# A change to a kernel

A Trainium2 kernel in Tile for eight cores. Each change is traced through the code before it is run; then its result is given, and at the end why.

## The inputs

From the reference program:

~~~python
kernel_name = 'mk_hybrid_d1_jaxref_r8_bd0821'
~~~

The reference program's inputs, by name, type and shape, before any split over the cores:

~~~text
L0_attn_a_x: bfloat16 [8, 256, 512]
L0_attn_a_w_qkv: bfloat16 [512, 768]
L0_attn_a_w_o: bfloat16 [512, 512]
L0_attn_b_wq: bfloat16 [512, 512]
L0_attn_b_wk: bfloat16 [512, 128]
L0_attn_b_wv: bfloat16 [512, 128]
L0_attn_b_wo: bfloat16 [512, 512]
L0_ffn_gate_w: bfloat16 [8, 512]
L0_ffn_base_w: bfloat16 [512, 512]
L0_ffn_base_b: bfloat16 [512]
L0_ffn_lora_A: bfloat16 [8, 16, 512]
L0_ffn_lora_B: bfloat16 [8, 512, 16]
~~~

## The kernel

This version passes the check below.

~~~python
import contextlib
import ml_dtypes
import numpy as np
import concourse.bass as bass
import concourse.tile as tile
from concourse import mybir
from concourse.libnrt import PhysicalAddress, get_dma_mask_from_physical, logical_to_physical_core_id
F32 = mybir.dt.float32
BF16 = mybir.dt.bfloat16
U32 = mybir.dt.uint32
I32 = mybir.dt.int32
ALU = mybir.AluOpType
AX = mybir.AxisListType
ACTF = mybir.ActivationFunctionType
P = 128
EPS = 1e-5
SAFE = 60
PAST = -1.6e38
def input_shard_spec():
    return {"L0_attn_a_x": (("core_a", "core_b", "hbm"), None, None)}
def _tables():
    i = np.arange(8, dtype=np.float64)
    inv = 1.0 / 10000.0 ** (2.0 * i / 16.0)
    ang = np.arange(256, dtype=np.float64)[None, :] * inv[:, None]
    cos, sin = np.cos(ang), np.sin(ang)
    p = np.arange(P)
    j, odd = (p % 16) // 2, p % 2
    tcos = cos[j]
    tsin = sin[j] * np.where(odd, 1.0, -1.0)[:, None]
    return tcos, tsin
def kernel(tc, ins, outs):
    nc = tc.nc
    out = outs[0]
    x_in = ins["L0_attn_a_x"]
    tcos, tsin = _tables()
    bf = ml_dtypes.bfloat16
    eye = np.eye(P)
    cst = np.zeros((P, 2 * P + 256 + 8), bf)
    cst[:, 0:P] = eye
    cst[:, P:2 * P] = eye[np.arange(P) ^ 1]
    cst[:, 2 * P:2 * P + 256] = tcos
    cst[:, 2 * P + 256:] = (np.arange(P)[:, None] // 16) == np.arange(8)[None, :]
    cstf = np.zeros((P, 264), np.float32)
    cstf[:, 0:256] = tsin
    cstf[:, 256:] = np.arange(8)
    cst_d = nc.inline_tensor(cst, name="cst_bf")
    cstf_d = nc.inline_tensor(cstf, name="cst_f32")
    with (
        tc.sbuf_pool(name="const", bufs=1) as cp,
        tc.sbuf_pool(name="work", bufs=2) as wp,
        tc.sbuf_pool(name="probs", bufs=6) as pp,
        tc.sbuf_pool(name="slow", bufs=1) as slow,
        tc.psum_pool(name="ps_s", bufs=3) as ps_s,
        tc.psum_pool(name="ps_m", bufs=1) as ps_m,
        tc.psum_pool(name="ps_o", bufs=1) as ps_o,
    ):
        nc.scalar.preload_act_table_set("natural_log_exp_and_others")
        pid = nc.sync.partition_id()
        every = [cp.tile([P, 7, n], BF16, name=f"every{i}") for i, n in enumerate((512, 256, 256))]
        warm = cp.tile([P, 512], BF16, name="warm")
        nc.vector.memset(warm[:], 0.0)
        ones = cp.tile([P, P], BF16, name="ones")
        nc.gpsimd.memset(ones[:], 1.0)
        ones_f = cp.tile([P, P], F32, name="ones_f")
        nc.gpsimd.memset(ones_f[:], 1.0)
        avg = cp.tile([P, P], BF16, name="avg")
        nc.gpsimd.memset(avg[:], -1.0 / 512)
        eps_t = cp.tile([P, 1], F32, name="eps_t")
        nc.gpsimd.memset(eps_t[:], EPS)
        xt = []
        for t in range(2):
            x_t = cp.tile([P, 512], BF16, name=f"x{t}")
            nc.sync.dma_start(out=x_t[:], in_=x_in[0, t * P:(t + 1) * P, :])
            xt.append(x_t)
        cb = cp.tile([P, 2 * P + 264], BF16, name="cb")
        cf = cp.tile([P, 264], F32, name="cf")
        wqkv_a = cp.tile([P, 4, 768], BF16, name="wqkv_a")
        wv = ins["L0_attn_a_w_qkv"].rearrange("(k p) n -> p k n", p=P)
        nc.scalar.dma_start(out=cb[:], in_=cst_d[:])
        nc.scalar.dma_start(out=wqkv_a[:, :, 0:512], in_=wv[:, :, 0:512])
        nc.sync.dma_start(out=wqkv_a[:, :, 512:768], in_=wv[:, :, 512:768])
        nc.sync.dma_start(out=cf[:], in_=cstf_d[:])
        ident, swap = cb[:, 0:P], cb[:, P:2 * P]
        tcs, mask8 = cb[:, 2 * P:2 * P + 256], cb[:, 2 * P + 256:]
        tsn = cf[:, 0:256]
        bw = cp.tile([P, 4, 512], BF16, name="bw")
        nc.sync.dma_start(out=bw[:], in_=ins["L0_ffn_base_w"].rearrange("(k p) n -> p k n", p=P))
        la = cp.tile([P, 512], BF16, name="la")
        nc.sync.dma_start(out=la[:], in_=ins["L0_ffn_lora_A"].rearrange("e r d -> (e r) d"))
        gw = cp.tile([8, 512], BF16, name="gw")
        nc.sync.dma_start(out=gw[:], in_=ins["L0_ffn_gate_w"][:, :])
        wo_a = cp.tile([P, 4, 512], BF16, name="wo_a")
        nc.sync.dma_start(out=wo_a[:], in_=ins["L0_attn_a_w_o"].rearrange("(k p) n -> p k n", p=P))
        lb = cp.tile([P, 4, 8, 16], BF16, name="lb")
        for k in range(4):
            nc.sync.dma_start(
                out=lb[:, k], in_=ins["L0_ffn_lora_B"][:, k * P:(k + 1) * P, :].rearrange("e p r -> p e r")
            )
        bias = cp.tile([P, 512], BF16, name="bias")
        nc.sync.dma_start(out=bias[:], in_=ins["L0_ffn_base_b"][:].partition_broadcast(P))
        wqkv_b = cp.tile([P, 4, 768], BF16, name="wqkv_b")
        for nm, lo, hi in (("wk", 512, 640), ("wv", 640, 768), ("wq", 0, 512)):
            nc.sync.dma_start(
                out=wqkv_b[:, :, lo:hi], in_=ins["L0_attn_b_" + nm].rearrange("(k p) n -> p k n", p=P)
            )
        wo_b = cp.tile([P, 4, 512], BF16, name="wo_b")
        nc.sync.dma_start(out=wo_b[:], in_=ins["L0_attn_b_wo"].rearrange("(k p) n -> p k n", p=P))
        wps = ps_s.tile([P, 512], F32, name="s")
        for i in range(12):
            nc.tensor.matmul(out=wps[:], lhsT=warm[:, 0:P], rhs=warm[:], start=True, stop=True)
        tri = cp.tile([P, P], BF16, name="tri")
        nc.gpsimd.memset(tri[:], 1.0)
        nc.gpsimd.affine_select(
            out=tri[:], in_=tri[:], pattern=[[1, P]], compare_op=ALU.is_ge, fill=0.0, base=0, channel_multiplier=-1
        )
        mfull = cp.tile([P, 8, P], BF16, name="mfull")
        kz, va = {}, {}
        for L in "ab":
            for t in range(2):
                kz[L, t] = cp.tile([P, 8, P], BF16, name=f"kz_{L}{t}")
                va[L, t] = cp.tile([P, 8, 17], BF16, name=f"va_{L}{t}")
                nc.gpsimd.memset(va[L, t][:], 1.0)
        nc.gpsimd.tensor_copy(out=mfull[:], in_=mask8.unsqueeze(2).to_broadcast([P, 8, P]))
        wq, wsb = {}, {"a": wqkv_a, "b": wqkv_b}
        def prep_w(L, engs):
            wq[L] = cp.tile([P, 4, 4, 8, 16], BF16, name=f"wq_{L}")
            for k in range(4):
                src = wsb[L][:, k, 0:512].rearrange("p (g r d) -> p r g d", g=8, r=4)
                engs[k](wq[L][:, k], src)
        def minus_mean(w):
            n = w.shape[2]
            pm = ps_m.tile([P, n], F32, name="m1", bufs=2)
            for k in range(4):
                nc.tensor.matmul(out=pm[:], lhsT=avg[:], rhs=w[:, k], start=k == 0, stop=k == 3)
            nm_ = wp.tile([P, n], BF16, name="wmean")
            cp_v(nm_[:], pm[:])
            return nm_
        def cp_v(o, i):
            return nc.vector.tensor_copy(out=o, in_=i)
        def cp_s(o, i):
            return nc.scalar.copy(out=o, in_=i)
        def keep_warm(n, rhs, lhs=None):
            ps = ps_s.tile([P, 512], F32, name="s")
            for _ in range(n):
                nc.tensor.matmul(out=ps[:], lhsT=ident if lhs is None else lhs, rhs=rhs, start=True, stop=True)
        def rstd(var_ap, mul):
            lv = wp.tile([P, 1], F32, name="lv")
            nc.scalar.activation(out=lv[:], in_=var_ap, func=ACTF.Ln, bias=eps_t[:], scale=mul)
            rs = wp.tile([P, 1], F32, name="rs")
            nc.scalar.activation(out=rs[:], in_=lv[:], func=ACTF.Exp, scale=-0.5)
            return rs
        def transpose4(src, t, nm, ev):
            pt = ps_m.tile([P, 4, P], BF16, name=f"m{t}", bufs=2)
            for k in range(4):
                nc.tensor.transpose(out=pt[:, k, :], in_=src[:, k * P:(k + 1) * P], identity=ident)
            dst = wp.tile([P, 4, P], BF16, name=nm)
            last["T", t] = ev(dst[:], pt[:])
            return dst
        q, last = {}, {}
        def neg_mean(sm):
            nm_ = wp.tile([P, 1], F32, name="nmean")
            nc.vector.tensor_scalar(out=nm_[:], in0=sm[:], scalar1=-1.0 / 512, scalar2=None, op0=ALU.mult)
            return nm_
        def inv_std(x_ap, nm_=None):
            sq = wp.tile([P, 512], F32, name="sq")
            ss = wp.tile([P, 1], F32, name="ss")
            nc.scalar.activation(
                out=sq[:], in_=x_ap, func=ACTF.Square, bias=0.0 if nm_ is None else nm_[:], accum_out=ss[:]
            )
            return rstd(ss[:], 1.0 / 512)
        def variance(x_ap):
            st = wp.tile([P, 6], F32, name="bnst")
            nc.vector.bn_stats(out=st[:], in_=x_ap)
            mv = wp.tile([P, 2], F32, name="bnmv")
            nc.vector.bn_aggr(out=mv[:], in_=st[:])
            return mv
        def project(L, t, x_ap, sm=None):
            ts_ = slice(t * P, (t + 1) * P)
            tc_, tn_, rs = tcs[:, ts_], tsn[:, ts_], None
            xn = wp.tile([P, 512], BF16, name=f"xn{t}")
            if sm is None:
                mv = variance(x_ap)
                ra = rstd(mv[:, 1:2], 1.0)
                nc.vector.tensor_scalar(
                    out=xn[:], in0=x_ap, scalar1=mv[:, 0:1], scalar2=ra[:], op0=ALU.subtract, op1=ALU.mult
                )
            else:
                nm_ = neg_mean(sm)
                nc.vector.tensor_scalar(out=xn[:], in0=x_ap, scalar1=nm_[:], scalar2=None, op0=ALU.add)
                rs = inv_std(xn[:])
            yield 2.5
            xT = transpose4(xn, t, f"xT{t}", cp_v)
            w = wsb[L]
            pk = ps_m.tile([P, 3, P], F32, name=f"m{t}", bufs=2)
            for k in range(4):
                nc.tensor.matmul(
                    out=pk[:, 0, :], lhsT=w[:, k, 512:640], rhs=xT[:, k, :], start=k == 0, stop=k == 3
                )
            kb = wp.tile([P, P], BF16, name="kb")
            cp_s(kb[:], pk[:, 0, :])
            if rs is not None:
                dg = wp.tile([P, P], F32, name="dg")
                nc.vector.tensor_scalar(out=dg[:], in0=ident, scalar1=rs[:], scalar2=None, op0=ALU.mult)
                nc.tensor.matmul(out=pk[:, 2, :], lhsT=ones_f[:], rhs=dg[:], start=True, stop=True)
                tc_t = wp.tile([P, P], BF16, name="tc_t")
                nc.vector.tensor_tensor(out=tc_t[:], in0=pk[:, 2, :], in1=tc_, op=ALU.mult)
                tn_t = wp.tile([P, P], F32, name="tn_t")
                nc.vector.tensor_tensor(out=tn_t[:], in0=pk[:, 2, :], in1=tn_, op=ALU.mult)
                tc_, tn_ = tc_t[:], tn_t[:]
            yield 1.0
            pq = ps_m.tile([P, 4, P], F32, name=f"m{t}", bufs=2)
            for r in range(4):
                for k in range(4):
                    lhs = wq[L][:, k, r].rearrange("p g d -> p (g d)")
                    last["q" + L, t] = nc.tensor.matmul(
                        out=pq[:, r, :], lhsT=lhs, rhs=xT[:, k, :], start=k == 0, stop=k == 3
                    )
            qb = wp.tile([P, 4, P], BF16, name="qb")
            cp_s(qb[:], pq[:])
            nc.tensor.matmul(out=pk[:, 1, :], lhsT=swap, rhs=kb[:], start=True, stop=True)
            k1 = wp.tile([P, P], BF16, name="k1")
            nc.vector.tensor_tensor(out=k1[:], in0=kb[:], in1=tc_, op=ALU.mult)
            k2 = wp.tile([P, P], BF16, name="k2")
            nc.vector.tensor_tensor(out=k2[:], in0=pk[:, 1, :], in1=tn_, op=ALU.mult)
            kr = wp.tile([P, P], BF16, name="kr")
            nc.vector.tensor_tensor(out=kr[:], in0=k1[:], in1=k2[:], op=ALU.add)
            def kzh(h):
                sl = slice(4 * h, 4 * h + 4)
                nc.vector.tensor_tensor(
                    out=kz[L, t][:, sl], in0=kr[:].unsqueeze(1).to_broadcast([P, 4, P]), in1=mfull[:, sl],
                    op=ALU.mult,
                )
            kzh(0)
            yield 1.5
            ps = ps_m.tile([P, 4, P], F32, name=f"m{t}", bufs=2)
            nc.tensor.matmul(
                out=ps[:].rearrange("p r q -> p (r q)"), lhsT=swap, rhs=qb[:].rearrange("p r q -> p (r q)"),
                start=True, stop=True,
            )
            q1 = wp.tile([P, 4, P], BF16, name="q1")
            nc.vector.tensor_tensor(
                out=q1[:], in0=qb[:], in1=tc_.unsqueeze(1).to_broadcast([P, 4, P]), op=ALU.mult
            )
            q2 = wp.tile([P, 4, P], BF16, name="q2")
            nc.vector.tensor_tensor(
                out=q2[:], in0=ps[:], in1=tn_.unsqueeze(1).to_broadcast([P, 4, P]), op=ALU.mult
            )
            q[L, t] = cp.tile([P, 4, P], BF16, name=f"q_{L}{t}")
            last[L, t] = nc.vector.tensor_tensor(out=q[L, t][:], in0=q1[:], in1=q2[:], op=ALU.add)
            yield 1.0
            pv = ps_m.tile([P, P], F32, name=f"m{t}", bufs=2)
            for k in range(4):
                nc.tensor.matmul(out=pv[:], lhsT=xT[:, k, :], rhs=w[:, k, 640:768], start=k == 0, stop=k == 3)
            nc.scalar.activation(
                out=va[L, t][:, :, 0:16], in_=pv[:].rearrange("p (g d) -> p g d", d=16), func=ACTF.Copy,
                scale=1.0 if rs is None else rs[:],
            )
            kzh(1)
            yield 0.5
        def attention(L, t, res, wo, nm):
            on = wp.tile([P, 512], BF16, name="on")
            yield "lock"
            def probs(hf, s):
                pbs = {}
                for kt in ((1, 0) if t else (0,)):
                    ps = ps_s.tile([P, 512], F32, name="s")
                    nc.tensor.matmul(
                        out=ps[:], lhsT=kz[L, kt][:, hf * 4 + s, :],
                        rhs=q[L, t][:].rearrange("p r q -> p (r q)"), start=True, stop=True,
                    )
                    pb = pp.tile([P, 4, P], BF16, name=f"pb{t}", bufs=5 + 3 * t)
                    nc.scalar.activation(
                        out=pb[:].rearrange("p r q -> p (r q)"), in_=ps[:], func=ACTF.Exp, scale=0.25
                    )
                    if kt == t and t == 0 and s % 2 and L == "a":
                        nc.vector.tensor_tensor(
                            out=pb[:], in0=pb[:], in1=tri[:].unsqueeze(1).to_broadcast([P, 4, P]), op=ALU.mult
                        )
                    elif kt == t:
                        nc.gpsimd.affine_select(
                            out=pb[:], in_=pb[:], pattern=[[0, 4], [1, P]], compare_op=ALU.is_ge, fill=0.0,
                            base=0, channel_multiplier=-1,
                        )
                    pbs[kt] = pb
                return pbs
            units = [(hf, s) for hf in range(2) for s in range(4)]
            ahead = 3 - t
            made = [probs(*u) for u in units[:ahead]]
            yield 0.5 * (1 + t) * ahead
            for i, (hf, s) in enumerate(units):
                if i + ahead < 8:
                    made.append(probs(*units[i + ahead]))
                if s == 0:
                    po = ps_o.tile([P, 16, 17], F32, name="o")
                for r in range(4):
                    for kt in range(1 + t):
                        nc.tensor.matmul(
                            out=po[:, s * 4 + r, :], lhsT=made[i][kt][:, r, :],
                            rhs=va[L, kt][:, hf * 4 + s, :], start=kt == 0, stop=kt == t,
                        )
                if t == 0 and L == "b" and 2 <= i < 6:
                    keep_warm(1, made[i][0][:].rearrange("p r q -> p (r q)"))
                yield 0.5 * (1 + t)
                if i == 4:
                    pr = ps_m.tile([P, 512], F32, name=f"m{t}", bufs=2)
                    out_half(on, t, 0, wo, pr)
                if s == 3:
                    rd = rden[:, "ab".index(L), t, hf]
                    nc.vector.reciprocal(out=rd, in_=po[:, :, 16])
                    nc.vector.tensor_tensor(
                        out=on[:, hf * 256:(hf + 1) * 256].rearrange("p (h d) -> p h d", d=16),
                        in0=po[:, :, 0:16], in1=rd.unsqueeze(2).to_broadcast([P, 16, 16]), op=ALU.mult,
                    )
                    yield 1.0
            out_half(on, t, 1, wo, pr, t == 1)
            yield "unlock"
            return (yield from residual(pr, t, res, nm))
        def out_half(on, t, hf, wo, pr, warm_up=False):
            pt = ps_m.tile([P, 2, P], BF16, name=f"m{t}", bufs=2)
            for j in range(2):
                k = 2 * hf + j
                nc.tensor.transpose(out=pt[:, j, :], in_=on[:, k * P:(k + 1) * P], identity=ident)
            if warm_up:
                keep_warm(2, on[:])
            oT = wp.tile([P, 2, P], BF16, name=f"oT{t}")
            (cp_s if t and hf else cp_v)(oT[:], pt[:])
            for j in range(2):
                k = 2 * hf + j
                nc.tensor.matmul(out=pr[:], lhsT=oT[:, j, :], rhs=wo[:, k, :], start=k == 0, stop=k == 3)
        def residual(pr, t, res, nm):
            xh = cp.tile([P, 512], BF16, name=nm)
            sm = wp.tile([P, 1], F32, name="sm")
            last["sum", t] = nc.vector.scalar_tensor_tensor(
                out=xh[:], in0=pr[:], scalar=1.0, in1=res, op0=ALU.mult, op1=ALU.add, accum_out=sm[:]
            )
            if t:
                rs = inv_std(xh[:], neg_mean(sm))
            else:
                rs = rstd(variance(xh[:])[:, 1:2], 1.0)
            yield 1.5
            return xh, rs, pr, res
        def attention_max(L, t, res, wo, nm):
            on = wp.tile([P, 512], BF16, name="on")
            for g in range(8):
                sc = slow.tile([P, 4, 2, P], F32, name="sc")
                for kt in range(1 + t):
                    ps = ps_s.tile([P, 4, P], F32, name="s")
                    for r in range(4):
                        nc.tensor.matmul(
                            out=ps[:, r, :], lhsT=q[L, t][:, r, :], rhs=kz[L, kt][:, g, :], start=True, stop=True
                        )
                    nc.vector.tensor_copy(out=sc[:, :, kt, :], in_=ps[:])
                nc.gpsimd.affine_select(
                    out=sc[:, :, t, :], in_=sc[:, :, t, :], pattern=[[0, 4], [-1, P]], compare_op=ALU.is_ge,
                    fill=-3.0e38, base=0, channel_multiplier=1,
                )
                mx = slow.tile([P, 4], F32, name="smax")
                nc.vector.tensor_reduce(
                    out=mx[:], in_=sc[:, :, 0:1 + t, :].rearrange("p r a b -> p r (a b)"), axis=AX.X, op=ALU.max
                )
                nc.vector.tensor_scalar(out=mx[:], in0=mx[:], scalar1=-0.25, scalar2=None, op0=ALU.mult)
                pb = slow.tile([P, 4, 2, P], BF16, name="spb")
                for r in range(4):
                    nc.scalar.activation(
                        out=pb[:, r, 0:1 + t, :], in_=sc[:, r, 0:1 + t, :], func=ACTF.Exp, scale=0.25,
                        bias=mx[:, r:r + 1],
                    )
                pT = slow.tile([P, 2, 4, P], BF16, name="spT")
                for kt in range(1 + t):
                    pt = ps_m.tile([P, 4, P], BF16, name=f"m{t}", bufs=2)
                    for r in range(4):
                        nc.tensor.transpose(out=pt[:, r, :], in_=pb[:, r, kt, :], identity=ident)
                    nc.vector.tensor_copy(out=pT[:, kt], in_=pt[:])
                po = ps_o.tile([P, 4, 17], F32, name="o")
                for r in range(4):
                    for kt in range(1 + t):
                        nc.tensor.matmul(
                            out=po[:, r, :], lhsT=pT[:, kt, r, :], rhs=va[L, kt][:, g, :], start=kt == 0, stop=kt == t
                        )
                rd = slow.tile([P, 4], F32, name="srd")
                nc.vector.reciprocal(out=rd[:], in_=po[:, :, 16])
                nc.vector.tensor_tensor(
                    out=on[:, g * 64:(g + 1) * 64].rearrange("p (h d) -> p h d", d=16),
                    in0=po[:, :, 0:16], in1=rd[:].unsqueeze(2).to_broadcast([P, 4, 16]), op=ALU.mult,
                )
            pr = ps_m.tile([P, 512], F32, name=f"m{t}", bufs=2)
            for hf in range(2):
                out_half(on, t, hf, wo, pr)
            return finished(residual(pr, t, res, nm))
        def finished(gen):
            while True:
                try:
                    next(gen)
                except StopIteration as stop:
                    return stop.value
        lls, tops = [], []
        for t in range(2):
            lls.append(cp.tile([P, 14], F32, name=f"ll{t}"))
            nc.vector.memset(lls[t][:, 8:14], PAST)
            tops.append(cp.tile([P, 8], F32, name=f"top{t}"))
            nc.vector.memset(tops[t][:, 2:8], PAST)
        rden = cp.tile([P, 2, 2, 2, 16], F32, name="rden")
        bwT = cp.tile([P, 4, 512], BF16, name="bwT")
        agT = cp.tile([P, 4, 136], BF16, name="agT")
        lbT = cp.tile([P, 512], BF16, name="lbT")
        def base_weights():
            for k in range(4):
                pt = ps_s.tile([P, 4, P], BF16, name="s")
                for o in range(4):
                    nc.tensor.transpose(out=pt[:, o, :], in_=bw[:, o, k * P:(k + 1) * P], identity=ident)
                cp_s(bwT[:, k, :], pt[:].rearrange("p o q -> p (o q)"))
        def ffn_weights():
            def tr4(srcs, n=P, idn=ident):
                pt = ps_m.tile([P, 4, n], BF16, name="m1", bufs=2)
                for o in range(4):
                    nc.tensor.transpose(out=pt[:, o, :], in_=srcs(o), identity=idn)
                return pt
            pt = tr4(lambda k: la[:, k * P:(k + 1) * P])
            cp_v(agT[:, :, 0:128], pt[:])
            yield 0.25
            pt = tr4(lambda k: gw[:, k * P:(k + 1) * P], 8, ident[0:8, 0:8])
            cp_v(agT[:, :, 128:136], pt[:])
            nw = minus_mean(agT)
            nc.vector.tensor_tensor(
                out=agT[:], in0=agT[:], in1=nw[:].unsqueeze(1).to_broadcast([P, 4, 136]), op=ALU.add
            )
            nw = minus_mean(bwT)
            nc.vector.tensor_tensor(
                out=bwT[:], in0=bwT[:], in1=nw[:].unsqueeze(1).to_broadcast([P, 4, 512]), op=ALU.add
            )
            yield 0.25
            pt = tr4(lambda k: lb[:, k].rearrange("p e r -> p (e r)"))
            nc.vector.tensor_scalar(
                out=lbT[:], in0=pt[:].rearrange("p o q -> p (o q)"), scalar1=2.0, scalar2=None, op0=ALU.mult
            )
            yield 0.25
        def ffn(xh, rs, po, res, t, nm, cols=None, give_way=False):
            ev = cp_s if t and cols else cp_v
            xT = transpose4(xh, t, f"xT{t}", cp_v)
            moved = last["T", t]
            xf = wp.tile([P, 512], F32, name=f"xf{t}")
            with tc.issue_after(moved.ins):
                nc.vector.tensor_tensor(out=xf[:], in0=po[:], in1=res, op=ALU.add)
            xb = wp.tile([P, 512], F32, name=f"xb{t}")
            for h in range(2):
                hs = slice(256 * h, 256 * h + 256)
                nc.gpsimd.tensor_tensor(out=xb[:, hs], in0=xf[:, hs], in1=bias[:, hs], op=ALU.add)
            if t and cols:
                keep_warm(3, xh[:])
            yield 2.0
            pl = ps_m.tile([P, 136], F32, name=f"m{t}", bufs=2)
            for k in range(4):
                nc.tensor.matmul(out=pl[:], lhsT=xT[:, k, :], rhs=agT[:, k, :], start=k == 0, stop=k == 3)
            ll, top = lls[t], tops[t]
            yield 1.0
            lg = pl[:, 128:136]
            mx = wp.tile([P, 8], F32, name="mx")
            nc.vector.max(out=mx[:], in_=lg)
            cp_v(ll[:, 0:8], lg)
            df = wp.tile([P, 8], F32, name="df")
            nc.vector.tensor_scalar(out=df[:], in0=lg, scalar1=mx[:, 0:1], scalar2=None, op0=ALU.subtract)
            cp_v(top[:, 0:2], mx[:, 0:2])
            ex = wp.tile([P, 8], F32, name="ex")
            nc.scalar.activation(out=ex[:], in_=df[:], func=ACTF.Exp, scale=rs[:])
            mr = wp.tile([P, 14], F32, name="mr")
            nc.vector.match_replace(
                out=mr[:], in_to_replace=top[:], in_values=ll[:], imm_value=2 * PAST
            )
            wf = wp.tile([P, 8], F32, name="wf")
            den = wp.tile([P, 1], F32, name="den")
            nc.vector.scalar_tensor_tensor(
                out=wf[:], in0=mr[:, 0:8], scalar=1.5 * PAST, in1=ex[:], op0=ALU.is_le, op1=ALU.mult, accum_out=den[:]
            )
            nc.vector.reciprocal(out=den[:], in_=den[:])
            lw = wp.tile([P, P], BF16, name="lw")
            nc.vector.scalar_tensor_tensor(
                out=lw[:].rearrange("p (e r) -> p e r", r=16),
                in0=pl[:, 0:128].rearrange("p (e r) -> p e r", r=16), scalar=den[:],
                in1=wf[:].unsqueeze(2).to_broadcast([P, 8, 16]), op0=ALU.mult, op1=ALU.mult,
            )
            yield 1.0
            pr = ps_m.tile([P, 512], F32, name=f"m{t}", bufs=2)
            for k in range(4):
                nc.tensor.matmul(out=pr[:], lhsT=xT[:, k, :], rhs=bwT[:, k, :], start=k == 0, stop=False)
            yield 0.5
            pw = ps_m.tile([P, P], BF16, name=f"m{t}", bufs=2)
            nc.tensor.transpose(out=pw[:], in_=lw[:], identity=ident)
            lwT = wp.tile([P, P], BF16, name="lwT")
            ev(lwT[:], pw[:])
            nc.tensor.matmul(out=pr[:], lhsT=lwT[:], rhs=lbT[:], start=False, stop=True)
            if t and not cols:
                keep_warm(4 * t, lbT[:], lwT[:])
            def finish(lo, hi, o, sm):
                return nc.vector.scalar_tensor_tensor(
                    out=o, in0=pr[:, lo:hi], scalar=rs[:], in1=xb[:, lo:hi], op0=ALU.mult, op1=ALU.add, accum_out=sm
                )
            if cols is None:
                xo = cp.tile([P, 512], F32, name=nm)
                sm = wp.tile([P, 1], F32, name="sm")
                finish(0, 512, xo[:], sm[:])
                yield 2.0
                return xo, sm
            while give_way and ("sum", 1) not in last:
                yield 0.5
            with tc.issue_after(last["sum", 1].ins) if give_way else contextlib.nullcontext():
                for lo, hi in cols:
                    x4[t, lo] = cp.tile([P, hi - lo], BF16, name=f"{nm}_{lo}")
                    x4_last[:] = [finish(lo, hi, x4[t, lo][:], None)]
            yield 2.0
        x4, x4_last = {}, []
        def check_range():
            okr = wp.tile([P, P], F32, name="okr")
            okc = wp.tile([P, 1], F32, name="okc")
            rdf = rden[:].rearrange("p a b c d -> p (a b c d)")
            nc.vector.tensor_scalar(out=okr[:], in0=rdf, scalar1=2.0 ** -SAFE, scalar2=None, op0=ALU.is_ge)
            nc.vector.scalar_tensor_tensor(
                out=okr[:], in0=rdf, scalar=2.0 ** SAFE, in1=okr[:], op0=ALU.is_le, op1=ALU.mult, accum_out=okc[:]
            )
            okb = wp.tile([P, 1], BF16, name="okb")
            cp_v(okb[:], okc[:])
            tot = ps_o.tile([P, 1], F32, name="o")
            nc.tensor.matmul(out=tot[:], lhsT=ones[:], rhs=okb[:], start=True, stop=True)
            badf = wp.tile([P, 16], F32, name="badf")
            nc.vector.tensor_scalar(
                out=badf[:], in0=tot[:].to_broadcast([P, 16]), scalar1=P * P - 0.5, scalar2=None, op0=ALU.is_lt
            )
            return badf
        bads = cp.tile([P, 8, 16], F32, name="bads")
        bad = cp.tile([P, 1], I32, name="bad")
        def stream(t):
            yield from project("a", t, xt[t][:])
            if t == 0:
                with tc.issue_after(last["qa", 1].ins):
                    base_weights()
            else:
                yield "proj"
                yield 4.0
            x1 = yield from attention("a", t, xt[t][:], wo_a, f"x1_{t}")
            yield "weights"
            x2, sm = yield from ffn(*x1, t, f"x2_{t}")
            yield from project("b", t, x2[:], sm)
            yield "have" if t == 0 else "need"
            last.pop(("sum", t))
            x3 = yield from attention("b", t, x2[:], wo_b, f"x3_{t}")
            steps = ffn(*x3, t, f"x4_{t}", [(0, 256), (256, 512)] if t else [(0, 512)], t == 0)
            if t == 1:
                yield next(steps)
                yield next(steps)
                x4["flag"] = check_range()
            yield from steps
        def weights():
            yield from ffn_weights()
            prep_w("b", [cp_v] * 4)
        prep_w("a", [cp_v, cp_s, cp_v, cp_s])
        live = [[0.0, 0, stream(0), ""], [0.5, 1, stream(1), ""]]
        held, have, done = None, False, {}
        while live:
            ready = [e for e in live if not (e[3] == "need" and not have or e[3] == "weights" and not done["weights"])]
            cur = min((e for e in ready if held in (None, e) or e[3] != "lock"), key=lambda e: e[:2])
            with tc.issue_after(last["a", 0].ins) if cur[1] == 2 else contextlib.nullcontext():
                step = next(cur[2], None)
            if step is None:
                live.remove(cur)
                if cur[1] == 2:
                    done["weights"] = True
            elif step == "lock":
                cur[3] = step
                held = held or cur
            elif step == "unlock":
                cur[3] = ""
                held = next((e for e in live if e[3] == "lock"), None)
                if "weights" not in done:
                    done["weights"] = False
                    live.append([cur[0] - 1.0, 2, weights(), ""])
                if cur[1] == 1 and not have:
                    cur[0] -= 6.0
                elif cur[1] == 0 and have:
                    cur[0] += 2.0
            elif step == "have":
                have = True
            elif step in ("need", "weights"):
                cur[3] = step
            elif step != "proj":
                cur[0] += step
        pieces = [(0, 0, 512), (1, 0, 256), (1, 256, 512)]
        with tc.collective(replica_groups=[list(range(8))], shared_outs=[*(e[:] for e in every), bads[:]], sems=4) as cc:
            for i, (t, lo, hi) in enumerate(pieces):
                if i == 1:
                    n = cc.remote_dma_broadcast_einops(
                        bads[:], x4["flag"][:], remote_sem=cc.sems[3], repeat="R p f -> S p R f"
                    )
                    cc.wait_inc(cc.sems[3], n, acquire=[bads[:]])
                for arm in tc.SwitchCoreId([mybir.EngineType.Pool], n=256):
                    parity = arm.node_id_4 & 1
                    rank, root = arm.logical % 8, arm.logical - arm.logical % 8
                    phys = [logical_to_physical_core_id(root + r, parity, trn_type="TRN2") for r in range(8)]
                    masks = [get_dma_mask_from_physical(phys[r], phys[0]) for r in range(8)]
                    if rank == 0:
                        if i == 0:
                            cc.wait_entry_barrier(synchronizes=[e[:] for e in every])
                        cc.wait_inc(cc.sems[i], sum(bin(m).count("1") for m in masks[1:]), acquire=[every[i][:]])
                    else:
                        dst = PhysicalAddress.from_phys(phys[0])
                        cc.remote_dma(
                            every[i][:, rank - 1], x4[t, lo][:], remote_sem=cc.sems[i], pid=dst.pnc,
                            routing_id=dst.rid, dma_engine_mask=masks[rank],
                        )
        for t, lo, hi in pieces:
            nc.scalar.dma_start(out=out[0, t * P:(t + 1) * P, lo:hi], in_=x4[t, lo][:])
        with tc.If(pid == 0):
            for i, (t, lo, hi) in enumerate(pieces):
                ts_ = slice(t * P, (t + 1) * P)
                nc.sync.dma_start(out=out[1:8, ts_, lo:hi].rearrange("r p n -> p r n"), in_=every[i][:])
        with tc.issue_after(x4_last[0].ins):
            nc.vector.tensor_reduce(
                out=bad[:], in_=bads[:].rearrange("p r f -> p (r f)"), axis=AX.X, op=ALU.max
            )
        with tc.If(nc.values_load(bad[0:1, 0:1], min_val=0, max_val=1) != 0):
            x2s, x4s = {}, {}
            for t in range(2):
                x1 = attention_max("a", t, xt[t][:], wo_a, f"x1_{t}")
                x2s[t], sm = finished(ffn(*x1, t, f"x2_{t}"))
                finished(project("b", t, x2s[t][:], sm))
            for t in range(2):
                x3 = attention_max("b", t, x2s[t][:], wo_b, f"x3_{t}")
                finished(ffn(*x3, t, f"x4s_{t}", [(0, 512)]))
                x4s[t] = x4[t, 0]
            again = slow.tile([P, 2, 8, 512], BF16, name="again")
            with tc.collective(replica_groups=[list(range(8))], shared_outs=[again[:]], sems=2) as cc:
                for t in range(2):
                    n = cc.remote_dma_broadcast_einops(
                        again[:, t], x4s[t][:], remote_sem=cc.sems[t], repeat="R p f -> S p R f"
                    )
                    cc.wait_inc(cc.sems[t], n, acquire=[again[:, t]])
            for t in range(2):
                nc.sync.dma_start(
                    out=out[:, t * P:(t + 1) * P, :].rearrange("r p n -> p r n"), in_=again[:, t]
                )
~~~

## The check

Each version is built for the chip and then run in the instruction-level simulator with its race detector on. The run must end, and the outputs must be finite and agree with the reference within bounds. A version can fail by a data race, a semaphore race, a deadlock, NaN or inf, wrong values, a read of memory that it has not written, or a refusal by the build. The simulator fills memory that was never written with NaN and refuses most reads of bytes that still belong to an earlier tile. Tile gives a tile its slot at its first write; tiles of one tag take their slots in the order in which the code first writes them, while other ready work may be reordered; a deadlock over slots is found when the kernel is built. The race detector takes semaphore waits and drains, with what follows from them, as order. Queue order serves between TensorE's matmuls and transposes, except in the row-tile case below; on another engine it does not order a compute instruction's write after an earlier compute instruction's read, whatever the distance. It also counts as data races, when nothing orders them, two engines on one PSUM bank and 32-partition quadrant, reads included; two matmuls from different row tiles of one tiling mode into one bank and quadrant; and two Pool instructions in which different Q7 cores both read or both write the same 16 partitions, the cores being counted from each operand's start partition. A wait on an engine's compute instruction covers its earlier compute instructions. Most reads of SBUF or PSUM bytes last written under another tensor's name are refused, padding included.

## Change 1, to the kernel above

~~~diff
--- before.py
+++ after.py
@@ -16,6 +16,7 @@
 EPS = 1e-5
 SAFE = 60
 PAST = -1.6e38
+FAR = 1e35
 def input_shard_spec():
     return {"L0_attn_a_x": (("core_a", "core_b", "hbm"), None, None)}
 def _tables():
@@ -257,7 +258,13 @@
             )
             kzh(1)
             yield 0.5
-        def attention(L, t, res, wo, nm):
+        def plus_bias(res, t):
+            rb = wp.tile([P, 512], F32, name=f"rb{t}")
+            for h in range(2):
+                hs = slice(256 * h, 256 * h + 256)
+                nc.gpsimd.tensor_tensor(out=rb[:, hs], in0=res[:, hs], in1=bias[:, hs], op=ALU.add)
+            return rb
+        def attention(L, t, res, wo, nm, rb=None):
             on = wp.tile([P, 512], BF16, name="on")
             yield "lock"
             def probs(hf, s):
@@ -312,9 +319,10 @@
                         in0=po[:, :, 0:16], in1=rd.unsqueeze(2).to_broadcast([P, 16, 16]), op=ALU.mult,
                     )
                     yield 1.0
+            rb = rb or plus_bias(res, t)
             out_half(on, t, 1, wo, pr, t == 1)
             yield "unlock"
-            return (yield from residual(pr, t, res, nm))
+            return (yield from residual(pr, t, res, rb, nm))
         def out_half(on, t, hf, wo, pr, warm_up=False):
             pt = ps_m.tile([P, 2, P], BF16, name=f"m{t}", bufs=2)
             for j in range(2):
@@ -327,7 +335,7 @@
             for j in range(2):
                 k = 2 * hf + j
                 nc.tensor.matmul(out=pr[:], lhsT=oT[:, j, :], rhs=wo[:, k, :], start=k == 0, stop=k == 3)
-        def residual(pr, t, res, nm):
+        def residual(pr, t, res, rb, nm):
             xh = cp.tile([P, 512], BF16, name=nm)
             sm = wp.tile([P, 1], F32, name="sm")
             last["sum", t] = nc.vector.scalar_tensor_tensor(
@@ -338,7 +346,7 @@
             else:
                 rs = rstd(variance(xh[:])[:, 1:2], 1.0)
             yield 1.5
-            return xh, rs, pr, res
+            return xh, rs, pr, rb
         def attention_max(L, t, res, wo, nm):
             on = wp.tile([P, 512], BF16, name="on")
             for g in range(8):
@@ -386,7 +394,7 @@
             pr = ps_m.tile([P, 512], F32, name=f"m{t}", bufs=2)
             for hf in range(2):
                 out_half(on, t, hf, wo, pr)
-            return finished(residual(pr, t, res, nm))
+            return finished(residual(pr, t, res, plus_bias(res, t), nm))
         def finished(gen):
             while True:
                 try:
@@ -434,65 +442,71 @@
                 out=lbT[:], in0=pt[:].rearrange("p o q -> p (o q)"), scalar1=2.0, scalar2=None, op0=ALU.mult
             )
             yield 0.25
-        def ffn(xh, rs, po, res, t, nm, cols=None, give_way=False):
-            ev = cp_s if t and cols else cp_v
+        def ffn(xh, rs, po, rb, t, nm, cols=None, give_way=False):
+            split = t == 1 and cols is not None
             xT = transpose4(xh, t, f"xT{t}", cp_v)
             moved = last["T", t]
-            xf = wp.tile([P, 512], F32, name=f"xf{t}")
+            xb = wp.tile([P, 512], F32, name=f"xb{t}")
             with tc.issue_after(moved.ins):
-                nc.vector.tensor_tensor(out=xf[:], in0=po[:], in1=res, op=ALU.add)
-            xb = wp.tile([P, 512], F32, name=f"xb{t}")
-            for h in range(2):
-                hs = slice(256 * h, 256 * h + 256)
-                nc.gpsimd.tensor_tensor(out=xb[:, hs], in0=xf[:, hs], in1=bias[:, hs], op=ALU.add)
-            if t and cols:
+                nc.vector.tensor_tensor(out=xb[:], in0=po[:], in1=rb[:], op=ALU.add)
+            if split:
                 keep_warm(3, xh[:])
             yield 2.0
-            pl = ps_m.tile([P, 136], F32, name=f"m{t}", bufs=2)
-            for k in range(4):
-                nc.tensor.matmul(out=pl[:], lhsT=xT[:, k, :], rhs=agT[:, k, :], start=k == 0, stop=k == 3)
+            pl = ps_m.tile([P, 2 * P + 8], F32, name=f"m{t}", bufs=2)
+            lg, lo, wx = pl[:, 0:8], pl[:, 8:8 + P], pl[:, 8 + P:]
+            for k in range(4):
+                nc.tensor.matmul(out=lg, lhsT=xT[:, k, :], rhs=agT[:, k, 128:136], start=k == 0, stop=k == 3)
+            for k in range(4):
+                nc.tensor.matmul(out=lo, lhsT=agT[:, k, 0:128], rhs=xT[:, k, :], start=k == 0, stop=k == 3)
             ll, top = lls[t], tops[t]
             yield 1.0
-            lg = pl[:, 128:136]
             mx = wp.tile([P, 8], F32, name="mx")
             nc.vector.max(out=mx[:], in_=lg)
             cp_v(ll[:, 0:8], lg)
+            cp_v(top[:, 0:2], mx[:, 0:2])
+            sh = wp.tile([P, 8], F32, name="sh")
+            nc.vector.tensor_scalar(out=sh[:], in0=lg, scalar1=mx[:, 0:1], scalar2=None, op0=ALU.subtract)
+            mr = wp.tile([P, 14], F32, name="mr")
+            nc.vector.match_replace(out=mr[:], in_to_replace=top[:], in_values=ll[:], imm_value=2 * FAR)
             df = wp.tile([P, 8], F32, name="df")
-            nc.vector.tensor_scalar(out=df[:], in0=lg, scalar1=mx[:, 0:1], scalar2=None, op0=ALU.subtract)
-            cp_v(top[:, 0:2], mx[:, 0:2])
-            ex = wp.tile([P, 8], F32, name="ex")
-            nc.scalar.activation(out=ex[:], in_=df[:], func=ACTF.Exp, scale=rs[:])
-            mr = wp.tile([P, 14], F32, name="mr")
-            nc.vector.match_replace(
-                out=mr[:], in_to_replace=top[:], in_values=ll[:], imm_value=2 * PAST
-            )
-            wf = wp.tile([P, 8], F32, name="wf")
+            nc.vector.scalar_tensor_tensor(
+                out=df[:], in0=mr[:, 0:8], scalar=FAR, in1=sh[:], op0=ALU.subtract, op1=ALU.min
+            )
+            ex = wp.tile([P, 8], BF16 if split else F32, name="ex")
             den = wp.tile([P, 1], F32, name="den")
-            nc.vector.scalar_tensor_tensor(
-                out=wf[:], in0=mr[:, 0:8], scalar=1.5 * PAST, in1=ex[:], op0=ALU.is_le, op1=ALU.mult, accum_out=den[:]
-            )
-            nc.vector.reciprocal(out=den[:], in_=den[:])
-            lw = wp.tile([P, P], BF16, name="lw")
-            nc.vector.scalar_tensor_tensor(
-                out=lw[:].rearrange("p (e r) -> p e r", r=16),
-                in0=pl[:, 0:128].rearrange("p (e r) -> p e r", r=16), scalar=den[:],
-                in1=wf[:].unsqueeze(2).to_broadcast([P, 8, 16]), op0=ALU.mult, op1=ALU.mult,
-            )
+            nc.scalar.activation(out=ex[:], in_=df[:], func=ACTF.Exp, scale=rs[:], accum_out=den[:])
+            wf, rd = ex, rs
+            if split:
+                rd = wp.tile([P, 1], F32, name="rsd")
+                nc.vector.tensor_scalar(out=rd[:], in0=rs[:], scalar1=den[:], scalar2=None, op0=ALU.divide)
+            else:
+                wf = wp.tile([P, 8], BF16, name="wf")
+                nc.vector.tensor_scalar(out=wf[:], in0=ex[:], scalar1=den[:], scalar2=None, op0=ALU.divide)
             yield 1.0
             pr = ps_m.tile([P, 512], F32, name=f"m{t}", bufs=2)
             for k in range(4):
-                nc.tensor.matmul(out=pr[:], lhsT=xT[:, k, :], rhs=bwT[:, k, :], start=k == 0, stop=False)
+                nc.tensor.matmul(out=pr[:], lhsT=xT[:, k, :], rhs=bwT[:, k, :], start=k == 0, stop=split and k == 3)
             yield 0.5
-            pw = ps_m.tile([P, P], BF16, name=f"m{t}", bufs=2)
-            nc.tensor.transpose(out=pw[:], in_=lw[:], identity=ident)
+            nc.tensor.matmul(
+                out=wx, lhsT=wf[:].unsqueeze(2).to_broadcast([P, 8, 16]), rhs=ident, start=True, stop=True
+            )
             lwT = wp.tile([P, P], BF16, name="lwT")
-            ev(lwT[:], pw[:])
-            nc.tensor.matmul(out=pr[:], lhsT=lwT[:], rhs=lbT[:], start=False, stop=True)
+            loT = wp.tile([P, P], F32, name="loT")
+            cp_s(loT[:], lo)
+            nc.vector.tensor_tensor(out=lwT[:], in0=loT[:], in1=wx, op=ALU.mult)
+            if split:
+                x5 = wp.tile([P, 512], F32, name="x5")
+                for hs in (slice(0, 256), slice(256, 512)):
+                    nc.vector.scalar_tensor_tensor(
+                        out=x5[:, hs], in0=pr[:, hs], scalar=rs[:], in1=xb[:, hs], op0=ALU.mult, op1=ALU.add
+                    )
+                xb, pr = x5, ps_s.tile([P, 512], F32, name="s")
+            nc.tensor.matmul(out=pr[:], lhsT=lwT[:], rhs=lbT[:], start=split, stop=True)
             if t and not cols:
                 keep_warm(4 * t, lbT[:], lwT[:])
             def finish(lo, hi, o, sm):
                 return nc.vector.scalar_tensor_tensor(
-                    out=o, in0=pr[:, lo:hi], scalar=rs[:], in1=xb[:, lo:hi], op0=ALU.mult, op1=ALU.add, accum_out=sm
+                    out=o, in0=pr[:, lo:hi], scalar=rd[:], in1=xb[:, lo:hi], op0=ALU.mult, op1=ALU.add, accum_out=sm
                 )
             if cols is None:
                 xo = cp.tile([P, 512], F32, name=nm)
@@ -538,10 +552,11 @@
             x1 = yield from attention("a", t, xt[t][:], wo_a, f"x1_{t}")
             yield "weights"
             x2, sm = yield from ffn(*x1, t, f"x2_{t}")
+            rb = plus_bias(x2, t)
             yield from project("b", t, x2[:], sm)
             yield "have" if t == 0 else "need"
             last.pop(("sum", t))
-            x3 = yield from attention("b", t, x2[:], wo_b, f"x3_{t}")
+            x3 = yield from attention("b", t, x2[:], wo_b, f"x3_{t}", rb)
             steps = ffn(*x3, t, f"x4_{t}", [(0, 256), (256, 512)] if t else [(0, 512)], t == 0)
             if t == 1:
                 yield next(steps)
~~~

### Trace

1. Inventory in diff order.
 - `FAR = 1e35` is a new constant.
 - `plus_bias` adds tags `rb0`/`rb1`, [128,512] F32 in `wp`, written by Pool in two halves.
 - `attention` gains `rb`; `residual` takes `rb` and returns it in place of `res`; `attention_max` passes `plus_bias(res, t)`.
 - `ffn`: tag `xf{t}` goes, and `xb` becomes one VectorE add. `pl` grows from 136 to 264 columns, with groups `lg` (0:8), `lo` (8:136) and `wx` (136:264). The top-2 selection is rewritten. Tags `lw` and `pw` go; `sh`, `rsd`, `loT`, `x5` and a `ps_s` tile come. `den` moves to ScalarE.
 - `stream` calls `plus_bias(x2, t)` before `project("b", ...)`.

2. `plus_bias`: is every operand legal for Pool? `res` is `xt[t][:]`, `x2` or `x2s[t][:]`, all SBUF, and `bias` is SBUF; the output is SBUF F32. No PSUM operand appears, which matters because the Trainium skill's PSUM page bars GpSimd from PSUM. All operands start at partition 0, so core k touches partitions 16k..16k+15 in every one. The halves are columns 0:256 and 256:512, so all 512 are written before `rb[:]` is read.

3. `rb = rb or plus_bias(res, t)`: in layer a `rb` is None, so the tile is made there. In layer b `rb` is a tile object and is kept if it is truthy. The tile class is not printed; an ordinary object is truthy. Were it falsy, `plus_bias` would merely recompute the same sum from `x2[:]`, so only a truth test that raises could hurt.

4. `rb{t}` slots: bufs is 2. The layer-a tile dies at the `xb` add in the first `ffn`; the layer-b tile is written after that `ffn` and read in the last one. At most one or two are live per tag. The fallback path makes them in turn: for each t, one from `attention_max`, consumed by the next `ffn`. No cycle over slots appears.

5. `xb = po + rb`: one PSUM input (`po`), one SBUF input, SBUF output. `po` is the attention's `pr` with tag `m{t}`, freed at this add. `issue_after(moved.ins)` names the `cp_v` of the transpose, on VectorE, which precedes it and does not depend on it.

6. Bank of `pl`: 264*4 = 1056 bytes, under 2048. `lg` runs k=0..3 with start at k=0, then `lo` starts and clears the bits of the whole bank. Is `lg` lost? Its accumulation is complete and only bits are cleared; the data stay readable. `wx` later does the same to finished `lg` and `lo`. `pq` already holds four groups this way. The non-split open group `pr` lies in another bank, since two live tiles do not share one, so `start=True` on `wx` cannot clear its bits before the `lwT` matmul adds.

7. Slots of `m{t}`, two each. Trip for t=0: attention `pr` in A, `out_half` pt in B, `transpose4` pt reuses B after `oT` is copied; `pl` then takes whichever of A (freed at `xb`) or B (freed at the `xT` copy) is free, `pr` the other. Both stay live until `lwT` and `finish`. Formerly `pw` was a third tile; now none is asked for between them. The next `m{t}` tile is in `project`, after `finish`. Tag `m1` is also used by `weights()`, but stream 1 is held at "weights" until `done["weights"]`. This closes.

8. The split `s` tile: `ps_s` has three slots. Its first writer is the matmul with `lwT`, and its last reader is `finish`, for t=1 under no `issue_after` (`give_way` false). Nothing later in tag order feeds `lwT`, so no wait runs backwards. For t=0, `finish` waits for `last["sum", 1]`; stream 0 then holds only `m0`, `xb0` and `rs` (one of two), while stream 1's residual needs the other `rs` slot. No cycle. The banks remain 3+2+2+1 = 8.

9. Orientation: `lo` = agT.T @ xT gives [(e r), token], 128x128. `wx`[m,n] sums broadcast wf[p,m] against the identity, giving wf[n, m//16]. Their product is [(e r), token], the layout the old transpose of `lw` gave, and it matches `lbT`.

10. `wx` operands: `wf` or `ex` is BF16, `ident` BF16, output F32 128x128. `lhsT` has dims 8 (step 1) and 16 (step 0), 128 columns, partition dim 128. Is a three-dim stationary pattern accepted? Other `lhsT` here are flattened; the operand encoding on the SBUF page carries step/num pairs for several dims, and nothing bars step 0 in a read. The builder's check is not printed; this is a residual risk, not a fault found.

11. Selection arithmetic. `top` is two maxima and six PAST; `ll` is eight logits and six PAST. `match_replace` puts 2e35 at the top two and at the six PAST. Top: 2e35-1e35 = 1e35, min with `sh` (<=0) gives `sh`. Others: logit-1e35 is about -1e35, so min gives that. `rs` <= 1/sqrt(1e-5), about 316, so the scaled value is at worst -3.2e37, finite; exp gives 0. `den` >= 1, so no division by zero. Columns 8:14 are not read.

12. Scaling. Non-split: wf = ex/den, pr = base + lora, times `rs`: as before. Split: x5 = rs*base + xb, then (rs/den)*lora + x5: equal. `den` is F32 while `ex` is BF16, so the accumulator is not low precision; the rounding of `ex` is a BF16 one, comparable to the old `lw`.

13. Names: `lo` is rebound by `for lo, hi in cols`, but `cp_s(loT[:], lo)` runs earlier, and `finish` has its own parameter `lo`. `finish` sees the rebound `pr`, `xb`, `rd` by closure, defined after the rebinding. `x5` is written in both halves before `xb[:, lo:hi]`.

14. `lwT`: `loT` SBUF, `wx` PSUM, one PSUM input. ScalarE's read of `lo`, VectorE's of `wx` and TensorE's write share one bank; Tile orders same-bank pairs, and `lwT` depends on both. `check_range` still falls after two `next(steps)`, since both yields remain. Space: xf out (8 KiB), rb in (8 KiB), x5 +4 KiB, loT +1 KiB: small growth.

15. Forecast: no fault follows from the printed lines. The riskiest new access is the broadcast stationary operand of `wx`, in a bank that still holds `lo`; clearing bits rather than data closes the second half, and matching 128x128 shapes support the first. A pass is expected, with a build refusal as the leading alternative.

Verdict before the run: it passes the check (chance of passing: 77 in 100).

### Result

The version was refused by the build.

~~~text
AssertionError: matmul: the stationary operand (lhsT) lowers to [[8, 128], [1, 8], [0, 16]], which must be a [K, M] pattern with exactly one free dimension (got 3 dims including the partition dim); slice or rearrange lhsT so its free dims merge (the compiler back end: "RHS AP can only have one free dimension")
~~~

## Trying a fix

The build refuses a matmul whose stationary operand lowers to [[8, 128], [1, 8], [0, 16]]: 128 partitions of 8 elements, then free dims of 8 with step 1 and 16 with step 0. Only the `wx` matmul has it, through `lhsT=wf[:].unsqueeze(2).to_broadcast([P, 8, 16])`, which the change added. Steps 1 and 0 cannot merge into one free dim. Step 10 asked whether such a pattern is accepted but called it no fault. The repair has to supply 128 real columns holding each weight 16 times. A VectorE copy into a [P, P] tile does so for both the split and the other branch, since both pass through `wf`. The other `lhsT` operands, `agT[:, k, 0:128]` and `lwT[:]` included, have one free dim.

~~~diff
--- before.py
+++ after.py
@@ -488,7 +488,7 @@
                 nc.tensor.matmul(out=pr[:], lhsT=xT[:, k, :], rhs=bwT[:, k, :], start=k == 0, stop=split and k == 3)
             yield 0.5
-            nc.tensor.matmul(
-                out=wx, lhsT=wf[:].unsqueeze(2).to_broadcast([P, 8, 16]), rhs=ident, start=True, stop=True
-            )
+            wr = wp.tile([P, P], BF16, name="wr")
+            cp_v(wr[:].rearrange("p (e r) -> p e r", r=16), wf[:].unsqueeze(2).to_broadcast([P, 8, 16]))
+            nc.tensor.matmul(out=wx, lhsT=wr[:], rhs=ident, start=True, stop=True)
             lwT = wp.tile([P, P], BF16, name="lwT")
             loT = wp.tile([P, P], F32, name="loT")
~~~

`wr[:]` lowers to 128 partitions and one free dim of 128, so the refusal goes, and the product still holds wf[n, m//16]. The new tag takes two slots of 256 bytes per partition; each use ends at the `wx` matmul, which waits for nothing later, so no slot cycle arises. The copy is BF16 to BF16 and rounds nothing. What remains is a fault the build never reached, such as the new divide, `match_replace` value or shared `pl` bank. Chance of passing: 84 in 100.

The patched version stopped with an error in the simulator.

~~~text
concourse.bass_interp.WorkerFailure: Worker process crashed during simulation: 1 (exit code 1), 2 (exit code 1), 3 (exit code 1), 4 (exit code 1), 5 (exit code 1), 6 (exit code 1), 7 (exit code 1), 8 (exit code 1)
Worker 1 raised NotImplementedError: DVE TensorScalarPtr wait:S[Activation_88]>=43 out=[dt.bfloat16@wf_654_set:[[8, 128], [1, 8]]] in=[dt.float32@ex_651_set:[[8, 128], [1, 8]], dt.float32@den_652_set:[[1, 128], [1, 1]]] op0=AluOpType.divide reverse0=False op1=AluOpType.bypass reverse1=False apply_transpose=False is_tensor_scalar_addr=False is_scalar_tensor_tensor=False is_tensor_tensor_scan=False negate_second_output=False  update:S[DVE_88]++1 layer=timed_kernel: divide has no VectorE implementation on trn2 (neuron-cc rejects it); use GpSimd
(The other workers' errors are in this exception's `raised`, and on stderr.)
~~~

### A second try, on top of the first

The first fault is gone: the build accepted the `wx` matmul, and a fault it hid now shows. All eight workers crashed; the printed message is worker 1's. It names a VectorE instruction with out `wf_654_set` (8 columns), in `ex_651_set` and scalar `den_652_set`, op0 divide, which has no VectorE implementation on trn2. That is the change's `out=wf[:], in0=ex[:], scalar1=den[:]` line. The split branch has the same slip in `out=rd[:], in0=rs[:]`, which would fail next. The repair has to supply the quotients by other operations. The version before the change took `nc.vector.reciprocal` of `den` in place and multiplied; one reciprocal ahead of the branch serves both lines. The message also names GpSimd, but this repair stays on VectorE.

~~~diff
--- before.py
+++ after.py
@@ -476,11 +476,12 @@
             den = wp.tile([P, 1], F32, name="den")
             nc.scalar.activation(out=ex[:], in_=df[:], func=ACTF.Exp, scale=rs[:], accum_out=den[:])
+            nc.vector.reciprocal(out=den[:], in_=den[:])
             wf, rd = ex, rs
             if split:
                 rd = wp.tile([P, 1], F32, name="rsd")
-                nc.vector.tensor_scalar(out=rd[:], in0=rs[:], scalar1=den[:], scalar2=None, op0=ALU.divide)
+                nc.vector.tensor_scalar(out=rd[:], in0=rs[:], scalar1=den[:], scalar2=None, op0=ALU.mult)
             else:
                 wf = wp.tile([P, 8], BF16, name="wf")
-                nc.vector.tensor_scalar(out=wf[:], in0=ex[:], scalar1=den[:], scalar2=None, op0=ALU.divide)
+                nc.vector.tensor_scalar(out=wf[:], in0=ex[:], scalar1=den[:], scalar2=None, op0=ALU.mult)
             yield 1.0
             pr = ps_m.tile([P, 512], F32, name=f"m{t}", bufs=2)
~~~

Both divides are gone, and reciprocal, then mult, are operations the passing kernel already ran on VectorE. `den` is at least about 1, so its reciprocal is finite; the in-place write waits for the ScalarE accumulator and adds no tile. The simulator stopped at the non-split branch of a first `ffn`, so everything later is untried: `wx` in the shared `pl` bank, `x5`, and the numerical bounds with a BF16 `ex`. Those were traced without a fault. Chance of passing: 86 in 100.

The patched version passed the check.

The run confirms both mends: the materialised columns for `wx`, and the reciprocal with multiplies for the two divides. Together they cure the faults for the check and add no order beyond the data's own. They give up the direct broadcast operand, at the price of tile `wr`, one VectorE copy and one reciprocal per `ffn`. The pass does not show whether the conditional `attention_max` path ran, and the patched version was not run on a chip.

## Why change 1 failed

Two rules decide the case, and both come from the messages. Outside DoubleRow, a matmul's stationary operand must lower to a pattern with exactly one free dimension. Two free dimensions merge only if the outer step equals the inner step times the inner count; for the broadcast that product is 0*16 = 0, and the outer step is 1. Before the change, TensorE's stationary operand here was `lw[:]`, a full [P, P] tile whose repeats VectorE had written, so no broadcast reached a matmul.

The second rule is that VectorE has no divide on trn2. The build accepted `ALU.divide`, and only the simulator refused it. Before the change, `nc.vector.reciprocal` and a multiplication by `den` gave the quotient.

On a chip. The build refuses this version, so no program exists and nothing reaches a chip.

The trace in hindsight. Step 10 went wrong. It asked the right question, "Is a three-dim stationary pattern accepted?", and answered "nothing bars step 0 in a read". That took the SBUF page's general tensor layout of several step/num pairs as permission for a matmul's stationary operand.

The printed code held a sign that step 10 mentioned and set aside. The weight block is flattened before use, `wq[L][:, k, r].rearrange("p g d -> p (g d)")`, and the other stationary operands also have one free dimension. Step 15 then rested on "matching 128x128 shapes", but the element count says nothing about whether the dimensions merge.

Step 12 checked the arithmetic of the two divides without asking whether VectorE has the operation, and the second run failed on that. The sign was again in the code: it paired `nc.vector.reciprocal` with a multiplication and used `ALU.divide` nowhere. Step 1 also misnamed a tag: `pw` was a variable whose tile carried `name=f"m{t}"`. Step 7 counts it correctly, and neither fault turns on it.

Steps 6, 9 and 11 hold, on the bank of `pl`, the orientation and the selection; the patched version keeps those lines, except that the `wx` matmul reads its repeated columns from `wr`, and it passed.

To carry over. When a change feeds a matmul a new `lhsT`, write out its step and count pairs and check that the free dimensions merge into one. A zero-step broadcast inside a dimension of step 1 does not merge; as a stationary operand it is refused, and writing the copies to a tile first, as here, is a cure. When a change brings in a new ALU operation, check that the engine has it, apart from whether the arithmetic is right; a build that accepts it does not settle that.
